# Memory-augmented linear attention followed by a gated-expert convolution, per image

A Trainium2 kernel in raw Bass, and a series of changes to it. Each change is traced through the code, then its result is given.

The kernel takes B images through group normalisation, attention with memory keys and values, a residual, a second group normalisation and a 3 by 3 convolution whose filters are a gated sum of three experts. Each engine runs its own `step(t, p)` under `run_steps`: unrolled steps from -1, a two-step `Fori`, then unrolled closing steps. Inside a step, `do(part, t, p, age)` runs a part for image `t - age`, so several images are in flight, and `turn` does the same for the shared group statistics. Many buffers exist once and others in two slots indexed by `p`; the PSUM buffers `ps_y`, `ps_att`, `ps_stat`, `ps_qkv` and `ps_conv` are reused by several stages. Counting semaphores order the parts: a part waits for its inputs at counts such as `b + 1`, and for the previous reader of its output at counts such as `b`.

## The inputs

The reference program's inputs, by name, type and shape:

~~~text
x: float32 [16, 128, 32, 32]
L0_conv_g1: float32 [128]
L0_conv_w_qkv: float32 [384, 128]
L0_conv_mem_kv: float32 [2, 4, 32, 4]
L0_conv_w_out: float32 [128, 128]
L0_conv_b_out: float32 [128]
L0_conv_g2: float32 [128]
L1_conv_expert_weight: float32 [3, 128, 128, 3, 3]
L1_conv_rconv_w: float32 [16, 128]
L1_conv_rconv_b: float32 [16]
L1_conv_fc_w: float32 [384, 256]
L1_conv_fc_b: float32 [384]
~~~

## The kernel

This version passes the check below. Parts that the changes do not touch are left out, as marked.

~~~python
from contextlib import ExitStack
import concourse.bass as bass
from concourse import mybir
F32 = mybir.dt.float32
F32R = mybir.dt.float32r
ALU = mybir.AluOpType
ACT = mybir.ActivationFunctionType
AX = mybir.AxisListType
def attention_condconv_kernel(
    nc: bass.Bass,
    x: bass.AP,
    g1: bass.AP,
    w_qkv: bass.AP,
    mem_kv: bass.AP,
    w_out: bass.AP,
    b_out: bass.AP,
    g2: bass.AP,
    expert_weight: bass.AP,
    rconv_w: bass.AP,
    rconv_b: bass.AP,
    fc_w: bass.AP,
    fc_b: bass.AP,
    out: bass.AP,
):
    B, C, H, W = x.shape
    N = H * W
    NT = N // 128
    _, HEADS, DH, MEM = mem_kv.shape
    HID = HEADS * DH
    K, CO, _, KH, KW = expert_weight.shape
    TAPS = KH * KW
    RC = rconv_w.shape[0]
    SP = 4
    CELL = (H // SP) * (W // SP)
    RF = RC * SP * SP
    GC = C // 32
    HH = H // 2
    QKV = 3 * HID
    QK = 2 * HID
    CEXT = C + 2
    GN_EPS, NORM_MIN = 1e-5, 1e-12
# ... lines 42 to 45 left out
    with ctx:
        def sb(name, shape, dt=F32):
            return ctx.enter_context(nc.sbuf_tensor(name, shape, dt))
        def psum(name, shape):
            return ctx.enter_context(nc.psum_tensor(name, shape, F32))
        def sem(name):
            return ctx.enter_context(nc.semaphore(name))
# ... lines 53 to 65 left out
        bias_raw = sb("bias_raw", [128, C])
        g1_c = sb("g1_c", [128, 1])
        g2_c = sb("g2_c", [128, 1])
        mem_c = sb("mem_c", [128, 2, MEM])
        memk_max = sb("memk_max", [128, 1])
        memk_t = sb("memk_t", [MEM, HID])
        memv_t = sb("memv_t", [128, HID])
        mem_ones = sb("mem_ones", [128, CEXT])
        expert_raw = sb("expert_raw", [128, K, C * TAPS])
        experts = sb("experts", [128, K, TAPS * CO])
        rconv_raw = sb("rconv_raw", [RC, C])
        rconv_t = sb("rconv_t", [128, RC])
        rconv_bias = sb("rconv_bias", [128, RC])
        fc = sb("fc", [128, K, RF + 1])
# ... lines 80 to 98 left out
        k_max_part = sb("k_max_part", [128, HID])
        k_max = sb("k_max", [128, 1])
        k_max_all = sb("k_max_all", [128, 1])
        k_half = sb("k_half", [128, NT // 2, HID])
        k_quarter = sb("k_quarter", [128, NT // 4, HID])
        k_exp = sb("k_exp", [128, NT, HID])
        memk_exp = sb("memk_exp", [128, HID])
        q_max = sb("q_max", [128, NT * HEADS])
        q_exp = sb("q_exp", [128, NT * HEADS, DH])
        q_sum = sb("q_sum", [128, NT * HEADS])
        q_rsum = sb("q_rsum", [128, NT * HEADS])
        k_rsum = sb("k_rsum", [128, 1])
        k_x = sb("k_x", [128, CEXT])
# ... lines 112 to 249 left out
        def tile(t):
            return slice(128 * t, 128 * t + 128)
        def half(h):
            return slice(512 * h, 512 * h + 512)
        def image(flat):
            return flat.rearrange("p (h w) -> p h w", w=W)
        def within(b):
            return not isinstance(b, int) or b < B
        def past(b, n):
            return not isinstance(b, int) or b >= n
        def slot_count(b, p):
            return 8 * (b - p) + 16
        OLDEST = 4
        STEPS = B + 5
        FIRST, LAST = 9, B - 1
        def run_steps(eng, step):
            for t in range(-1, FIRST):
                step(t, t % 2)
            with eng.Fori(FIRST, LAST - 1, 2) as i:
                step(i, FIRST % 2)
                step(i + 1, 1 - FIRST % 2)
            for t in range(LAST, STEPS):
                step(t, t % 2)
        GAP = 3
        def columns(j):
            if not isinstance(j, int):
                return slice(0, 2)
            return slice(0 if j < B else 1, 2 if j >= GAP else 1)
        def turn(part, t, p, age):
            j = t - age
            if not isinstance(j, int) or 0 <= j < B + GAP:
                part(j, (p - age) % 2)
        def do(part, t, p, age, *args):
            b = t - age
            if not isinstance(b, int) or 0 <= b < B:
                part(b, (p - age) % 2, *args)
        def once(part, t, at, *args):
            if isinstance(t, int) and t == at:
                part(*args)
        block = ctx.enter_context(nc.Block())
        @block.sync
        def _(sp):
            def load_xa(b, p):
                if past(b, 2):
                    sp.wait_ge(x1_done, b - 1)
                    sp.wait_ge(x1_hi_done, b - 1)
                sp.dma_start(xa[p][:, :], x_d[b]).then_inc(xa_loaded[p], 16)
            def load_xb(b, p):
                if past(b, 2):
                    sp.wait_ge(x2_done, b - 1)
                sp.dma_start(xb[p][:, :], x_d[b]).then_inc(xb_loaded[p], 16)
            def store(b, p):
                sp.wait_ge(result_done, 2 * (b + 1))
                sp.dma_start(out_d[b], result[p]).then_inc(stored[p], 16)
            def flat(img):
                return img[:, :, :].bitcast(F32).rearrange("p h w -> p (h w)")
            def shift_images(b, p):
                sp.wait_ge(img_hi_done, b + 1)
                sp.dma_start(flat(left_hi[p])[:, 1:N], flat(img_hi[p])[:, 0:N - 1]).then_inc(shifted[p], 16)
                sp.dma_start(flat(right_hi[p])[:, 0:N - 1], flat(img_hi[p])[:, 1:N]).then_inc(shifted[p], 16)
                sp.wait_ge(img_lo_done, b + 1)
                sp.dma_start(flat(left_lo[p])[:, 1:N], flat(img_lo[p])[:, 0:N - 1]).then_inc(shifted[p], 16)
                sp.dma_start(flat(right_lo[p])[:, 0:N - 1], flat(img_lo[p])[:, 1:N]).then_inc(shifted[p], 16)
            def load_constants():
                sp.dma_start(wqkv_raw[:, :, :], w_qkv.rearrange("(s o) c -> o s c", s=3)).then_inc(consts_loaded, 16)
                sp.dma_start(g1_c[:, :], g1.rearrange("(c a) -> c a", a=1)).then_inc(consts_loaded, 16)
                sp.dma_start(mem_c[:, :, :], mem_kv.rearrange("s h d m -> (h d) s m")).then_inc(consts_loaded, 16)
                sp.dma_start(wout_raw[:, :], w_out).then_inc(consts_loaded, 16)
                sp.dma_start(bias_raw[:, :], b_out.rearrange("(a c) -> a c", a=1).to_broadcast((128, C))).then_inc(consts_loaded, 16)
                sp.dma_start(rconv_raw[:, :], rconv_w).then_inc(consts_loaded, 16)
            def load_late_constants():
                sp.dma_start(g2_c[:, :], g2.rearrange("(c a) -> c a", a=1)).then_inc(late_consts_loaded, 16)
                sp.dma_start(rconv_bias[:, :], rconv_b.rearrange("(a r) -> a r", a=1).to_broadcast((128, RC))).then_inc(late_consts_loaded, 16)
                sp.dma_start(fc[:, :, 0:RF], fc_w.rearrange("(k c) j -> c k j", k=K)).then_inc(late_consts_loaded, 16)
                sp.dma_start(fc[:, :, RF:RF + 1], fc_b.rearrange("(k c a) -> c k a", k=K, a=1), allow_slow_non_contiguous=True).then_inc(late_consts_loaded, 16)
                sp.dma_start(expert_raw[:, :, :], expert_weight.rearrange("k o c i j -> o k (c i j)")).then_inc(experts_loaded, 16)
            def step(t, p):
                once(load_late_constants, t, 1)
                once(load_constants, t, 0)
                do(load_xa, t, p, -1)
                do(load_xb, t, p, 2)
                do(shift_images, t, p, 3)
                do(store, t, p, 4)
            run_steps(sp, step)
            for p in range(2):
                sp.wait_ge(stored[p], 16 * (B // 2))
        CONSTS, LATE_CONSTS = 16 * 6, 16 * 4
        EXPERT_GROUPS = [(k, first, min(4, TAPS - first)) for k in range(K) for first in range(0, TAPS, 4)]
        EXPERT_FILLS = len(EXPERT_GROUPS)
        @block.gpsimd
        def _(pool):
# ... lines 341 to 376 left out
            def gn1_shift(b, p):
                pool.wait_ge(rstd_done, b + 1)
                nc.gpsimd.tensor_tensor(shift1[p][:, :], nmean[p][:, 0:1], rstd[p][:, 0:1], ALU.mult).then_inc(shift1_done, 1)
            def normalise1(b, p):
                pool.wait_ge(xa_loaded[p], slot_count(b, p))
# ... lines 382 to 384 left out
                pool.wait_ge(shift1_done, b + 1).then_inc(x1_started, 1)
                nc.gpsimd.tensor_scalar(x1[:, :], xa[p][:, :], rstd[p][:, 0:1], shift1[p][:, :], ALU.mult, ALU.add).then_inc(x1_done, 1)
            def low1(b, p):
                pool.wait_ge(x1_done, b + 1)
                pool.wait_ge(x1_hi_done, b + 1)
                if past(b, 1):
                    pool.wait_ge(qkv_ps, NT * b)
                nc.gpsimd.tensor_tensor(x1_lo[:, :], x1[:, :], x1_hi[:, :].bitcast(F32), ALU.subtract).then_inc(x1_lo_done, 1)
            def rms1(b, p):
                pool.wait_ge(ssq1_done, b + 1)
                if past(b, 1):
# ... lines 396 to 398 left out
            def x_scale(b, p):
                pool.wait_ge(x_nt_done, 2 * (b + 1))
                pool.wait_ge(scale1_done, b + 1)
                nc.gpsimd.tensor_tensor(x_nt[p][:, :, 0:C], x_nt[p][:, :, 0:C],
                                        scale1[:, :].unsqueeze(2).to_broadcast((128, NT, C)),
                                        ALU.mult).then_inc(x_scaled_done, 1)
            def q_normalise(b, p):
                pool.wait_ge(q_rsum_done, b + 1)
                nc.gpsimd.tensor_tensor(q_exp[:, :, :], q_exp[:, :, :],
                                        q_rsum[:, :].unsqueeze(2).to_broadcast((128, NT * HEADS, DH)),
                                        ALU.mult).then_inc(q_norm_done, 1)
            def rms2(b, p):
                pool.wait_ge(ssq2_done, b + 1)
                if past(b, 1):
                    pool.wait_ge(y_scaled_done, b)
                nc.gpsimd.tensor_tensor(scale2[:, :], ssq2[:, :], minus_half[:, :], ALU.pow).then_inc(scale2_done, 1)
            def routing_products(b, p):
                if not past(b, 1):
                    pool.wait_ge(setup_dve, 1)
                pool.wait_ge(pooled_c_done, b + 1)
                if past(b, 1):
                    pool.wait_ge(route_y_ps, b)
                nc.gpsimd.tensor_tensor(route_prod[:, :, :],
                                        rconv_t[:, :].unsqueeze(2).to_broadcast((128, RC, SP * SP)),
                                        pooled_c[:, :].unsqueeze(1).to_broadcast((128, RC, SP * SP)),
                                        ALU.mult).then_inc(route_prod_done, 1)
            def filters_low(b, p):
                pool.wait_ge(w_full_done, b + 1)
# ... lines 427 to 432 left out
            def image_edges(b, p):
                pool.wait_ge(shifted[p], 32 * (b - p) + 64)
                for img, column in ((left_hi, 0), (left_lo, 0), (right_hi, W - 1), (right_lo, W - 1)):
                    last = nc.gpsimd.tensor_tensor(img[p][:, :, column:column + 1], zeros[:, :].unsqueeze(2), zeros[:, :].unsqueeze(2), ALU.add)
                last.then_inc(edges_done, 1)
            def step(t, p):
                do(rms1, t, p, 3)
# ... lines 440 to 451 left out
        def _(act):
# ... lines 453 to 476 left out
            def qkv_evacuate(b, p, t):
# ... lines 478 to 482 left out
                act.wait_ge(qkv_ps, NT * b + t + 1)
                nc.scalar.activation(qk[:, t, :], ps_qkv[t % 2][:, 0:QK], ACT.Copy, scale=scale1[:, t:t + 1]).then_inc(qkv_done, 1)
            def memk_exponent(b, p):
                act.wait_ge(memk_sub_done, b + 1)
                nc.scalar.activation(memk_exp[0:MEM, :], memk_exp[0:MEM, :], ACT.Exp).then_inc(memk_exp_done, 1)
            def k_exponent(b, p):
                act.wait_ge(k_sub_done, b + 1)
                nc.scalar.activation(k_exp[:, :, :], k_exp[:, :, :], ACT.Exp).then_inc(k_exp_done, 1)
            def q_exponent(b, p):
                act.wait_ge(q_sub_done, b + 1)
                nc.scalar.activation(q_exp[:, :, :], q_exp[:, :, :], ACT.Exp).then_inc(q_exp_done, 1)
            def k_x_evacuate(b, p):
                act.wait_ge(k_x_ps, b + 1)
                if past(b, 1):
                    act.wait_ge(x_k_ps, b)
                    act.wait_ge(k_rsum_done, b)
                nc.scalar.activation(k_x[:, :], ps_att[:, 0:CEXT], ACT.Copy).then_inc(k_x_done, 1)
            def x_k_evacuate(b, p):
                act.wait_ge(x_k_ps, b + 1)
                if past(b, 1):
                    act.wait_ge(context_ps, b)
                nc.scalar.activation(x_k[:, :], ps_att[:, 0:HID], ACT.Copy).then_inc(x_k_done, 1)
            def q_evacuate(b, p, h):
                if past(b, 2):
                    act.wait_ge(y_ps, b - 1)
                act.wait_ge(q_t_ps, 2 * b + h + 1)
                nc.scalar.activation(q_t[p][:, half(h)], ps_y[:, half(h)], ACT.Copy).then_inc(q_t_done, 1)
            def squares2(b, p):
                act.wait_ge(y_ps, b + 1)
                if past(b, 1):
                    act.wait_ge(ssq2_done, b)
                    act.wait_ge(ssq2_sum_done, b)
                    act.wait_ge(y_t_ps, b)
                for t in range(NT):
                    last = nc.scalar.activation(y_scaled[:, t, :], ps_y[:, tile(t)], ACT.Square, accum_out=ssq2_sum[:, t:t + 1])
                last.then_inc(ssq2_sum_done, 1)
            def image_high(b, p):
                act.wait_ge(nmean_done, b + GAP + 1)
                if past(b, 2):
                    act.wait_ge(conv_ps, 2 * (b - 1))
                nc.scalar.activation(img_hi[p][:, :, :], image(x2[p][:, :]), ACT.Identity, bias=nmean[(p + GAP) % 2][:, 1:2]).then_inc(img_hi_done, 1)
            def gate_exponent(b, p):
                act.wait_ge(route_zr_done, b + 1)
                nc.scalar.activation(route_e[:, :], route_zr[:, :], ACT.Exp, scale=-1.0).then_inc(route_e_done, 1)
            def filters_first(b, p):
                if not past(b, 1):
                    act.wait_ge(experts_ready[0], (EXPERT_FILLS + 1) // 2)
                    act.wait_ge(experts_ready[1], EXPERT_FILLS // 2)
                act.wait_ge(gate_n_done, b + 1)
                if past(b, 1):
                    act.wait_ge(w_second_done, b)
                nc.scalar.activation(w_first, experts[:, 0, :], ACT.Copy, scale=gate_n[:, 0:1]).then_inc(w_first_done, 1)
            def filters_high(b, p):
                act.wait_ge(w_full_done, b + 1)
                if past(b, 2):
                    act.wait_ge(conv_ps, 2 * (b - 1))
                nc.scalar.activation(w_hi[p][:, :, :].rearrange("p t o -> p (t o)"), w_full[:, :], ACT.Copy).then_inc(w_hi_done, 1)
            def results(b, p, h):
                if not past(b, 1):
                    act.wait_ge(expert_tiles, EXPERT_FILLS)
                act.wait_ge(gmean2_done, b + 1)
                act.wait_ge(conv_ps, 2 * b + h + 1)
                if past(b, 2):
                    act.wait_ge(stored[p], slot_count(b - 2, p))
                nc.scalar.activation(result[p][:, half(h)], ps_conv[h][:, :], ACT.Identity, bias=gmean2[p][:, :]).then_inc(result_done, 1)
            def expert_evacuate(n):
                k, first, taps = EXPERT_GROUPS[n]
                act.wait_ge(expert_tiles, n + 1)
                nc.scalar.activation(experts[:, k, first * CO:(first + taps) * CO], ps_conv[n % 2][:, 0:taps * CO], ACT.Copy).then_inc(experts_ready[n % 2], 1)
            def step(t, p):
                do(gate_exponent, t, p, 4)
                do(qkv_evacuate, t, p, 2, 4)
                do(qkv_evacuate, t, p, 2, 5)
                do(filters_first, t, p, 4)
                do(qkv_evacuate, t, p, 2, 6)
                do(qkv_evacuate, t, p, 2, 7)
                do(results, t, p, 5, 0)
                once(expert_evacuate, t, 3, 6)
                once(expert_evacuate, t, 2, 4)
                do(filters_high, t, p, 4)
                do(q_exponent, t, p, 2)
                do(high1, t, p, 1)
                do(squares1, t, p, 1, 0)
                do(memk_exponent, t, p, 2)
                do(k_exponent, t, p, 2)
                do(squares1, t, p, 1, 1)
                do(x_copy, t, p, 1, 0)
                do(results, t, p, 5, 1)
                do(k_x_evacuate, t, p, 2)
                do(x_copy, t, p, 1, 1)
                do(x_k_evacuate, t, p, 2)
                do(q_evacuate, t, p, 2, 0)
                once(expert_evacuate, t, 1, 0)
                do(qkv_evacuate, t, p, 1, 0)
                once(expert_evacuate, t, 3, 8)
                do(qkv_evacuate, t, p, 1, 1)
                do(q_evacuate, t, p, 2, 1)
                do(image_high, t, p, 3)
                do(qkv_evacuate, t, p, 1, 2)
                do(qkv_evacuate, t, p, 1, 3)
                do(squares2, t, p, 2)
                once(expert_evacuate, t, 1, 2)
            run_steps(act, step)
        @block.vector
        def _(dve):
            v = nc.vector
            def constants():
                dve.wait_ge(consts_loaded, CONSTS)
                dve.wait_ge(setup_pe, 1)
                v.tensor_scalar(wqkv_t[:, :], ps_y[:, 0:QKV], g1_c[:, :], None, ALU.mult)
                v.tensor_copy(rconv_t[:, :], ps_y[:, 512:512 + RC]).then_inc(setup_dve, 1)
                dve.wait_ge(setup_act, 1)
                v.tensor_tensor(wqk_lo[:, :], wqkv_t[:, 0:QK], wqk_hi[:, :].bitcast(F32), ALU.subtract).then_inc(setup_dve, 1)
                dve.wait_ge(setup_pe, 2)
                v.tensor_copy(wout_t[:, :], ps_att[:, 0:C])
# ... lines 598 to 602 left out
            def gn1_stats(b, p):
# ... lines 604 to 606 left out
                for h in range(2):
                    last = v.bn_stats(stats1[:, h, :], xa[p][:, half(h)])
                last.then_inc(stats1_done, 1)
            def gn1_aggregate(b, p):
                if past(b, 1):
                    dve.wait_ge(gmean_ps, b)
# ... lines 613 to 624 left out
            def differences(j, p):
                dve.wait_ge(nmean_done, j + 1)
                c = columns(j)
                v.tensor_tensor(dev[:, c], meanvar[:, c, 0], nmean[p][:, c], ALU.add).then_inc(dev_done, 1)
# ... lines 629 to 642 left out
            def rms1(b, p):
                dve.wait_ge(ssq1_sum_done, 2 * (b + 1))
                if past(b, 1):
                    dve.wait_ge(scale1_done, b)
                v.tensor_scalar(ssq1[:, :], ssq1_sum[:, :], 1.0 / C, NORM_MIN ** 2 / C, ALU.mult, ALU.max).then_inc(ssq1_done, 1)
# ... lines 648 to 653 left out
            def k_quarters(b, p):
                dve.wait_ge(k_half_done, b + 1)
                if past(b, 1):
                    dve.wait_ge(k_part_done, b)
                v.tensor_tensor(k_quarter[:, :, :], k_half[:, 0:NT // 4, :], k_half[:, NT // 4:NT // 2, :], ALU.max).then_inc(k_quarter_done, 1)
            def k_partial_max(b, p):
                dve.wait_ge(k_quarter_done, b + 1)
                if past(b, 1):
                    dve.wait_ge(k_part_ps, b)
                v.tensor_tensor(k_max_part[:, :], k_quarter[:, 0, :], k_quarter[:, 1, :], ALU.max).then_inc(k_part_done, 1)
            def k_maximum(b, p):
                dve.wait_ge(k_part_ps, b + 1)
                if past(b, 1):
                    dve.wait_ge(k_max_all_done, b)
                v.tensor_reduce(k_max[:, :], ps_att[:, 0:128], AX.X, ALU.max).then_inc(k_max_done, 1)
            def k_maximum_all(b, p):
                dve.wait_ge(k_max_done, b + 1)
                if past(b, 1):
                    dve.wait_ge(k_shift_ps, b)
                v.tensor_scalar(k_max_all[:, :], k_max[:, :], memk_max[:, :], None, ALU.max).then_inc(k_max_all_done, 1)
# ... lines 674 to 694 left out
            def q_sums(b, p):
                dve.wait_ge(q_exp_done, b + 1)
                if past(b, 1):
                    dve.wait_ge(q_rsum_done, b)
                v.tensor_reduce(q_sum[:, :], q_exp[:, :, :], AX.X, ALU.add).then_inc(q_sum_done, 1)
            def q_reciprocal(b, p):
                dve.wait_ge(q_sum_done, b + 1)
                if past(b, 1):
                    dve.wait_ge(q_norm_done, b)
                v.reciprocal(q_rsum[:, :], q_sum[:, :]).then_inc(q_rsum_done, 1)
            def k_sums(b, p):
                dve.wait_ge(k_x_done, b + 1)
                if past(b, 1):
                    dve.wait_ge(mix_done, b)
                v.reciprocal(k_rsum[:, :], k_x[:, C:C + 1]).then_inc(k_rsum_done, 1)
            def context_mask(b, p):
                dve.wait_ge(context_ps, b + 1)
                if past(b, 1):
                    dve.wait_ge(mix_ps, b)
                v.tensor_tensor(context[:, :], ps_att[:, 0:HID], head_mask[:, :], ALU.mult).then_inc(context_done, 1)
            def mix_evacuate(b, p):
                dve.wait_ge(mix_ps, b + 1)
                dve.wait_ge(k_rsum_done, b + 1)
                if past(b, 2):
                    dve.wait_ge(y_ps, b - 1)
                v.scalar_tensor_tensor(mix[p][:, :], ps_att[:, 0:C], k_rsum[:, :], bias_share[:, :], ALU.mult, ALU.add).then_inc(mix_done, 1)
            def rms2_mean(b, p):
                dve.wait_ge(ssq2_sum_done, b + 1)
                if past(b, 1):
                    dve.wait_ge(scale2_done, b)
                v.tensor_scalar(ssq2[:, :], ssq2_sum[:, :], 1.0 / C, NORM_MIN ** 2 / C, ALU.mult, ALU.max).then_inc(ssq2_done, 1)
            def y_scale(b, p):
                dve.wait_ge(scale2_done, b + 1)
                dve.wait_ge(ssq2_sum_done, b + 1)
                if past(b, 1):
                    dve.wait_ge(y_t_ps, b)
                v.tensor_tensor(y_scaled[:, :, :], ps_y[:, :].rearrange("p (t c) -> p t c", c=C),
                                scale2[:, :].unsqueeze(2).to_broadcast((128, NT, C)), ALU.mult).then_inc(y_scaled_done, 1)
            def residual1(b, p):
                if not past(b, 1):
                    dve.wait_ge(late_consts_loaded, LATE_CONSTS)
                dve.wait_ge(y_t_ps, b + 1)
                dve.wait_ge(xb_loaded[p], slot_count(b, p))
                if past(b, 2):
                    dve.wait_ge(img_hi_done, b - 1)
                    dve.wait_ge(img_lo_done, b - 1)
                    dve.wait_ge(pooled_done, b - 1)
                v.scalar_tensor_tensor(x2[p][:, :], ps_y[:, :], g2_c[:, :], xb[p][:, :], ALU.mult, ALU.add).then_inc(x2_done, 1)
            def gn2_stats(b, p):
                dve.wait_ge(x2_done, b + 1)
                if past(b, 1):
                    dve.wait_ge(meanvar2_done, b)
                for h in range(2):
                    last = v.bn_stats(stats2[:, h, :], x2[p][:, half(h)])
                last.then_inc(stats2_done, 1)
            def gn2_aggregate(b, p):
                if past(b, 1):
                    dve.wait_ge(gmean_ps, b + GAP)
                    dve.wait_ge(spread_done, b + GAP)
                dve.wait_ge(stats2_done, b + 1).then_inc(stats2_read, 1)
                v.bn_aggr(meanvar[:, 1, :], stats2[:, :, :].rearrange("p h s -> p (h s)")).then_inc(meanvar2_done, 1)
# ... lines 756 to 761 left out
            def gn2_centre(b, p):
                dve.wait_ge(nmean_done, b + GAP + 1)
                dve.wait_ge(pooled_done, b + 1)
                if past(b, 1):
                    dve.wait_ge(route_prod_done, b)
                v.tensor_scalar(pooled_c[:, :], pooled[:, :], 1.0 / CELL, nmean[(p + GAP) % 2][:, 1:2], ALU.mult, ALU.add).then_inc(pooled_c_done, 1)
            def image_low(b, p):
                dve.wait_ge(nmean_done, b + GAP + 1)
                dve.wait_ge(img_hi_done, b + 1)
                if past(b, 2):
# ... lines 772 to 774 left out
            def route_bias(b, p):
# ... lines 776 to 778 left out
                v.tensor_tensor(route_y[:, 0:RF].rearrange("p (r s) -> p r s", s=SP * SP),
                                ps_stat[:, 0:RF].rearrange("p (r s) -> p r s", s=SP * SP),
                                rconv_bias[:, :].unsqueeze(2).to_broadcast((128, RC, SP * SP)), ALU.add).then_inc(route_y_done, 1)
            def route_sums(b, p):
                dve.wait_ge(route_y_done, b + 1)
                if past(b, 1):
                    dve.wait_ge(route_sum_done, b)
                    dve.wait_ge(route_zr_done, b)
                for k in range(K):
                    last = v.scalar_tensor_tensor(route_terms[:, k, :], route_y[:, :], 0.0, fc[:, k, :], ALU.max, ALU.mult,
                                                  accum_out=route_sum[:, k:k + 1])
                last.then_inc(route_sum_done, 1)
            def route_relu(b, p):
                dve.wait_ge(route_sum_done, b + 1)
                if past(b, 1):
                    dve.wait_ge(route_e_done, b)
                v.tensor_scalar(route_zr[:, :], route_sum[:, :], 0.0, None, ALU.max).then_inc(route_zr_done, 1)
# ... lines 796 to 805 left out
            def gate_scale(b, p):
                dve.wait_ge(gate_done, b + 1)
                dve.wait_ge(rstd_done, b + GAP + 1)
                if past(b, 1):
                    dve.wait_ge(w_full_done, b)
                    dve.wait_ge(w_first_done, b)
                v.tensor_scalar(gate_n[:, :], gate[:, :], rstd[(p + GAP) % 2][:, 1:2], None, ALU.mult).then_inc(gate_n_done, 1)
            def expert_evacuate(n):
                k, first, taps = EXPERT_GROUPS[n]
                dve.wait_ge(expert_tiles, n + 1)
                v.tensor_copy(experts[:, k, first * CO:(first + taps) * CO], ps_conv[n % 2][:, 0:taps * CO]).then_inc(experts_ready[n % 2], 1)
            def filters_second(b, p):
                if not past(b, 1):
                    dve.wait_ge(experts_ready[0], (EXPERT_FILLS + 1) // 2)
                    dve.wait_ge(experts_ready[1], EXPERT_FILLS // 2)
                dve.wait_ge(gate_n_done, b + 1)
                dve.wait_ge(w_first_done, b + 1)
                if past(b, 1):
                    dve.wait_ge(w_full_done, b)
                v.scalar_tensor_tensor(w_second[:, :], experts[:, 1, :], gate_n[:, 1:2], w_first, ALU.mult, ALU.add).then_inc(w_second_done, 1)
            def filters_third(b, p):
                dve.wait_ge(w_second_done, b + 1)
                if past(b, 1):
                    dve.wait_ge(w_hi_done, b)
                    dve.wait_ge(w_lo_done, b)
                v.scalar_tensor_tensor(w_full[:, :], experts[:, 2, :], gate_n[:, 2:3], w_second[:, :], ALU.mult, ALU.add).then_inc(w_taps_done, 1)
            def filters_centre(b, p):
                dve.wait_ge(w_taps_done, b + 1)
                centre = w_full[:, CO * (TAPS // 2):CO * (TAPS // 2 + 1)]
                v.tensor_tensor(centre, centre, ident[:, :], ALU.add).then_inc(w_full_done, 1)
            def gn2_mean(b, p):
                dve.wait_ge(nmean_done, b + GAP + 1)
                if past(b, 2):
                    dve.wait_ge(result_done, 2 * (b - 1))
                v.tensor_scalar(gmean2[p][:, :], nmean[(p + GAP) % 2][:, 1:2], -1.0, None, ALU.mult).then_inc(gmean2_done, 1)
            def step(t, p):
                do(q_subtract, t, p, 2)
                do(k_maximum, t, p, 2)
                do(k_maximum_all, t, p, 2)
                do(y_scale, t, p, 3)
                do(k_subtract, t, p, 2)
                do(q_sums, t, p, 2)
                do(q_reciprocal, t, p, 2)
                do(residual1, t, p, 3)
                do(gn2_stats, t, p, 3)
                do(rms1, t, p, 1)
                do(gn2_aggregate, t, p, 3)
                do(gn2_pool, t, p, 3)
                turn(means, t, p, 0)
                do(k_sums, t, p, 2)
                turn(differences, t, p, 0)
                do(gn2_centre, t, p, 3)
                turn(spreads, t, p, 0)
                do(context_mask, t, p, 2)
                turn(variances, t, p, 0)
                do(mix_evacuate, t, p, 2)
                once(expert_evacuate, t, 1, 1)
                do(gn2_mean, t, p, 4)
                once(constants, t, 0)
                do(gn1_stats, t, p, -1)
                once(expert_evacuate, t, 3, 7)
                do(route_bias, t, p, 3)
                once(expert_evacuate, t, 2, 5)
                do(route_sums, t, p, 3)
                do(route_relu, t, p, 3)
                do(rms2_mean, t, p, 2)
                do(gate_sum, t, p, 3)
                do(gate_reciprocal, t, p, 3)
                do(gate_scale, t, p, 3)
                do(image_low, t, p, 3)
                do(gn1_aggregate, t, p, -1)
                do(filters_second, t, p, 3)
                once(expert_evacuate, t, 1, 3)
                do(k_halves, t, p, 1)
                do(filters_third, t, p, 3)
                do(q_maximum, t, p, 1)
                do(k_quarters, t, p, 1)
                do(filters_centre, t, p, 3)
                do(k_partial_max, t, p, 1)
            run_steps(dve, step)
        @block.tensor
        def _(pe):
            mm = nc.tensor.matmul
            tr = nc.tensor.transpose
            def constants():
                pe.wait_ge(pool_consts, 1)
                pe.wait_ge(consts_loaded, CONSTS)
                for s in range(3):
                    tr(ps_y[:, tile(s)], wqkv_raw[:, s, :], ident[:, :])
                tr(ps_y[:, 512:512 + RC], rconv_raw[:, :], ident[0:RC, 0:RC]).then_inc(setup_pe, 1)
                tr(ps_att[:, 0:C], wout_raw[:, :], ident[:, :])
                tr(ps_att[0:MEM, 128:256], mem_c[:, 0, :], ident[:, :])
                tr(ps_att[0:MEM, 256:384], mem_c[:, 1, :], ident[:, :]).then_inc(setup_pe, 1)
                pe.wait_ge(setup_dve, 3)
            def expert_transpose(n):
                k, first, taps = EXPERT_GROUPS[n]
                if n == 0:
                    pe.wait_ge(experts_loaded, 16)
                if n >= 2:
                    pe.wait_ge(experts_ready[n % 2], n // 2)
                by_tap = expert_raw[:, k, :].rearrange("o (c t) -> o t c", t=TAPS)
                for tap in range(first, first + taps):
                    last = tr(ps_conv[n % 2][:, tile(tap - first)], by_tap[:, tap, :], ident[:, :])
                last.then_inc(expert_tiles, 1)
            def group_means(j, p):
                if not past(j, 1):
# ... lines 912 to 922 left out
            def group_variances(j, p):
                pe.wait_ge(spread_done, j + 1)
                c = columns(j)
                mm(ps_stat[:, c], group_avg[:, :], spread[:, c], start=True, stop=True).then_inc(gvar_ps, 1)
# ... lines 927 to 950 left out
            def k_shift(b, p):
                pe.wait_ge(k_max_all_done, b + 1)
                mm(ps_att[:, 0:HID], k_max_all[:, :].to_broadcast((128, 128)), ident[:, :], start=True, stop=True).then_inc(k_shift_ps, 1)
            def key_contexts(b, p):
# ... lines 955 to 958 left out
                for t in range(NT):
                    last = mm(ps_att[:, 0:CEXT], k_exp[:, t, :], x_nt[p][:, t, :], start=False, stop=(t == NT - 1))
                last.then_inc(k_x_ps, 1)
            def key_context_transpose(b, p):
                pe.wait_ge(k_x_done, b + 1)
                tr(ps_att[:, 0:HID], k_x[:, 0:C], ident[:, :]).then_inc(x_k_ps, 1)
            def contexts(b, p):
                pe.wait_ge(x_k_done, b + 1)
                mm(ps_att[:, 0:HID], memv_t[:, :], memk_exp[:, :], start=True, stop=False)
                mm(ps_att[:, 0:HID], wqkv_t[:, QK:QKV], x_k[:, :], start=False, stop=True).then_inc(context_ps, 1)
            def mixes(b, p):
                pe.wait_ge(context_done, b + 1)
                mm(ps_att[:, 0:C], context[:, :], wout_t[:, :], start=True, stop=True).then_inc(mix_ps, 1)
            def q_transpose(b, p, h):
                pe.wait_ge(q_norm_done, b + 1)
                if past(b, 1):
                    pe.wait_ge(x2_done, b)
                for t in range(NT // 2):
                    tt = NT // 2 * h + t
                    last = tr(ps_y[:, tile(tt)], q_exp[:, HEADS * tt:HEADS * (tt + 1), :].rearrange("p h d -> p (h d)"), ident[:, :])
                last.then_inc(q_t_ps, 1)
            def outputs(b, p):
                pe.wait_ge(mix_done, b + 1)
                pe.wait_ge(q_t_done, 2 * (b + 1))
                if past(b, 1):
                    pe.wait_ge(x2_done, b)
                for t in range(NT):
                    last = mm(ps_y[:, tile(t)], q_t[p][:, tile(t)], mix[p][:, :], start=True, stop=True)
                last.then_inc(y_ps, 1)
            def y_transpose(b, p):
                pe.wait_ge(y_scaled_done, b + 1)
                for t in range(NT):
                    last = tr(ps_y[:, tile(t)], y_scaled[:, t, :], ident[:, :])
                last.then_inc(y_t_ps, 1)
            def routing(b, p):
                pe.wait_ge(route_prod_done, b + 1)
                pe.wait_ge(rstd_done, b + GAP + 1)
                mm(ps_stat[:, 0:RF], rstd[(p + GAP) % 2][:, 1:2].to_broadcast((128, 128)), route_prod[:, :, :].rearrange("p r s -> p (r s)"),
                   start=True, stop=True).then_inc(route_y_ps, 1)
            IDLE_PRODUCTS = {"key_contexts": {2: 22, 3: 4}, "project": {2: 14, 3: 14}, "x_transpose": {3: 11},
                             "k_part_transpose": {1: 8, 2: 5, 3: 22}, "k_shift": {1: 8, 2: 7, 3: 7}, "y_transpose": {2: 2, 3: 2}}
            def keep_busy(t, place):
                if not isinstance(t, int) or t not in IDLE_PRODUCTS[place]:
                    return
                turns = t if place == "key_contexts" else t + 1
                pe.wait_ge(gvar_done, turns)
                if turns > GAP:
                    pe.wait_ge(route_y_done, turns - GAP)
                for _ in range(IDLE_PRODUCTS[place][t]):
                    mm(ps_stat[:, 256:512], wqk_hi[:, 0:128], wqk_hi[:, :], start=True, stop=True)
            TAP_ORDER = [TAPS // 2] + [tap for tap in range(TAPS) if tap != TAPS // 2]
            def convolution(b, p):
                pe.wait_ge(w_lo_done, b + 1)
                pe.wait_ge(img_lo_done, b + 1)
                pe.wait_ge(img_hi_done, b + 1)
                pe.wait_ge(edges_done, b + 1)
                for h in range(2):
                    if past(b, 1):
                        pe.wait_ge(result_done, 2 * (b - 1) + h + 1)
                    n = 0
                    for tap in TAP_ORDER:
                        down = tap // KW - 1
                        top, bottom = max(HH * h, -down), min(HH * (h + 1), H - down)
                        hi, lo = ((left_hi, left_lo), (img_hi, img_lo), (right_hi, right_lo))[tap % KW]
                        into = ps_conv[h][:, W * (top - HH * h):W * (bottom - HH * h)]
                        for weight, pixels in ((w_hi[p], hi[p]), (w_hi[p], lo[p]), (w_lo[p], hi[p])):
                            last = mm(into, weight[:, tap, :], pixels[:, top + down:bottom + down, :],
                                      start=(n == 0), stop=(n == 3 * TAPS - 1))
                            n += 1
                            if n == 3 * TAPS:
                                last.then_inc(conv_ps, 1)
                            yield
            def step(t, p):
                convolving = not isinstance(t, int) or OLDEST <= t < OLDEST + B
                products = convolution(t - OLDEST, (p - OLDEST) % 2) if convolving else iter(())
                def conv(n):
                    for _ in range(n):
                        next(products, None)
                conv(1)
                once(expert_transpose, t, 2, 6)
                conv(3)
                once(expert_transpose, t, 3, 8)
                conv(2)
                keep_busy(t, "key_contexts")
                do(key_contexts, t, p, 2)
                do(project, t, p, 1, 0)
                conv(2)
                do(q_transpose, t, p, 2, 0)
                do(key_context_transpose, t, p, 2)
                turn(group_means, t, p, 0)
                do(q_transpose, t, p, 2, 1)
                do(contexts, t, p, 2)
                once(expert_transpose, t, 1, 1)
                do(project, t, p, 1, 1)
                conv(1)
                turn(group_variances, t, p, 0)
                do(mixes, t, p, 2)
                do(project, t, p, 1, 2)
                conv(1)
                do(project, t, p, 1, 3)
                do(outputs, t, p, 2)
                once(expert_transpose, t, 1, 2)
                do(routing, t, p, 3)
                conv(4)
                do(project, t, p, 1, 4)
                once(constants, t, 0)
                conv(1)
                do(project, t, p, 1, 5)
                conv(1)
                once(expert_transpose, t, 1, 3)
                conv(6)
                keep_busy(t, "project")
                do(project, t, p, 1, 6)
                conv(1)
                do(project, t, p, 1, 7)
                conv(5)
                once(expert_transpose, t, 1, 4)
                once(expert_transpose, t, 1, 5)
                conv(1)
                once(expert_transpose, t, 2, 7)
                conv(14)
                once(expert_transpose, t, 0, 0)
                keep_busy(t, "x_transpose")
                do(x_transpose, t, p, 0, 0)
                do(x_transpose, t, p, 0, 1)
                keep_busy(t, "k_part_transpose")
                do(k_part_transpose, t, p, 1)
                conv(5)
                keep_busy(t, "k_shift")
                do(k_shift, t, p, 1)
                conv(5)
                keep_busy(t, "y_transpose")
                do(y_transpose, t, p, 2)
                conv(1)
            run_steps(pe, step)
_INS = ['x', 'L0_conv_g1', 'L0_conv_w_qkv', 'L0_conv_mem_kv', 'L0_conv_w_out', 'L0_conv_b_out', 'L0_conv_g2',
        'L1_conv_expert_weight', 'L1_conv_rconv_w', 'L1_conv_rconv_b', 'L1_conv_fc_w', 'L1_conv_fc_b']
def kernel(**inputs):
    import numpy as _np
# ... lines 1098 to 1102 left out
    for name in _INS:
        a = _np.ascontiguousarray(inputs[name])
        arrays[f"in_{name}_dram"] = a
        args.append(nc.dram_tensor(f"in_{name}_dram", a.shape, _mybir.dt.from_np(a.dtype), kind="ExternalInput").ap())
    shape = inputs["x"].shape
    args.append(nc.dram_tensor("out_0_dram", shape, _mybir.dt.float32, kind="ExternalOutput").ap())
# ... lines 1109 to 1112 left out
~~~

## The check

Each version is built for the chip and then run in the instruction-level simulator with its race detector on. The run must end, and the outputs must be finite and agree with the reference within bounds. A version can fail by a data race (a PSUM bank conflict among them), a semaphore race, a deadlock, NaN or inf, wrong values, a read of memory that it has not written, or a refusal by the build. The simulator fills memory that was never written with NaN and refuses most reads of bytes that still belong to an earlier tile.

## Change 1, to the kernel above

~~~diff
--- before.py
+++ after.py
@@ -847,12 +847,12 @@
                 do(q_sums, t, p, 2)
                 do(q_reciprocal, t, p, 2)
                 do(residual1, t, p, 3)
+                do(rms1, t, p, 1)
                 do(gn2_stats, t, p, 3)
-                do(rms1, t, p, 1)
+                do(gn1_aggregate, t, p, 0)
                 do(gn2_aggregate, t, p, 3)
                 do(gn2_pool, t, p, 3)
                 turn(means, t, p, 0)
-                do(k_sums, t, p, 2)
                 turn(differences, t, p, 0)
                 do(gn2_centre, t, p, 3)
                 turn(spreads, t, p, 0)
~~~

In the vector `step`, the change moves `rms1` ahead of `gn2_stats`, adds a call of `gn1_aggregate` at age 0 beside the one at age -1, and takes out the call of `k_sums`. Two things are to be checked: whether `k_rsum` is written and `k_rsum_done` reaches the counts that `mix_evacuate` and `k_x_evacuate` wait for, and whether `gn1_aggregate` runs exactly once per image.

`k_sums` writes `k_rsum` and carries `.then_inc(k_rsum_done, 1)`. The vector `step` called it once, at age 2, and that call is gone. `mix_evacuate`, on the same queue, keeps `dve.wait_ge(k_rsum_done, b + 1)`, so image 0, reached in step 2, waits for a count that `k_sums` no longer supplies. That fault would stall the vector queue in step 2.

`run_steps` begins at `t = -1`, and `do` takes `b = t - age`. The age -1 call runs `gn1_aggregate(0)` in step -1, and the added age 0 call runs `gn1_aggregate(0)` again in step 0. Its twin `gn2_aggregate` fills `meanvar[:, 1, :]`, so its own result is column 0 of `meanvar`, read by `differences`. `if past(b, 1):` skips the `gmean_ps` wait for image 0, and every call ahead of it in step 0 has a negative image, so none runs.

Only queue position separates the two writes of `meanvar`, and the Trainium skill's VectorE page says the gap between ops is no data-visibility fence. Both calls aggregate image 0, so these two writes would agree on a chip; the detector's ordering rule breaks, two steps ahead of the starved wait.

Verdict: it fails with a data race.

Result: the version failed with a data race.

~~~text
RaceCondition: Single-core race (core 0)
WRITE(meanvar) without proper synchronization with prior op WRITE(meanvar) which is DVE instruction #3, but this WRITE is only synchronized with DVE instructions through #2.
Prior Instruction I-2033 : DVE BNStatsAggregate out=[dt.float32@meanvar_set:[[4, 128], [1, 2]]] in=[dt.float32@stats1_set:[[12, 128], [1, 12]]]  update:S[meanvar1_done]++1
Current Instruction I-2035 : DVE BNStatsAggregate out=[dt.float32@meanvar_set:[[4, 128], [1, 2]]] in=[dt.float32@stats1_set:[[12, 128], [1, 12]]]  update:S[meanvar1_done]++1
~~~

## Change 2, to the kernel above

This one passes the check and is taken as given; some later changes start from it.

~~~diff
--- before.py
+++ after.py
@@ -995,17 +995,6 @@
                 pe.wait_ge(rstd_done, b + GAP + 1)
                 mm(ps_stat[:, 0:RF], rstd[(p + GAP) % 2][:, 1:2].to_broadcast((128, 128)), route_prod[:, :, :].rearrange("p r s -> p (r s)"),
                    start=True, stop=True).then_inc(route_y_ps, 1)
-            IDLE_PRODUCTS = {"key_contexts": {2: 22, 3: 4}, "project": {2: 14, 3: 14}, "x_transpose": {3: 11},
-                             "k_part_transpose": {1: 8, 2: 5, 3: 22}, "k_shift": {1: 8, 2: 7, 3: 7}, "y_transpose": {2: 2, 3: 2}}
-            def keep_busy(t, place):
-                if not isinstance(t, int) or t not in IDLE_PRODUCTS[place]:
-                    return
-                turns = t if place == "key_contexts" else t + 1
-                pe.wait_ge(gvar_done, turns)
-                if turns > GAP:
-                    pe.wait_ge(route_y_done, turns - GAP)
-                for _ in range(IDLE_PRODUCTS[place][t]):
-                    mm(ps_stat[:, 256:512], wqk_hi[:, 0:128], wqk_hi[:, :], start=True, stop=True)
             TAP_ORDER = [TAPS // 2] + [tap for tap in range(TAPS) if tap != TAPS // 2]
             def convolution(b, p):
                 pe.wait_ge(w_lo_done, b + 1)
@@ -1039,7 +1028,6 @@
                 conv(3)
                 once(expert_transpose, t, 3, 8)
                 conv(2)
-                keep_busy(t, "key_contexts")
                 do(key_contexts, t, p, 2)
                 do(project, t, p, 1, 0)
                 conv(2)
@@ -1067,7 +1055,6 @@
                 conv(1)
                 once(expert_transpose, t, 1, 3)
                 conv(6)
-                keep_busy(t, "project")
                 do(project, t, p, 1, 6)
                 conv(1)
                 do(project, t, p, 1, 7)
@@ -1078,16 +1065,12 @@
                 once(expert_transpose, t, 2, 7)
                 conv(14)
                 once(expert_transpose, t, 0, 0)
-                keep_busy(t, "x_transpose")
                 do(x_transpose, t, p, 0, 0)
                 do(x_transpose, t, p, 0, 1)
-                keep_busy(t, "k_part_transpose")
                 do(k_part_transpose, t, p, 1)
                 conv(5)
-                keep_busy(t, "k_shift")
                 do(k_shift, t, p, 1)
                 conv(5)
-                keep_busy(t, "y_transpose")
                 do(y_transpose, t, p, 2)
                 conv(1)
             run_steps(pe, step)
~~~

## Change 3, on top of change 2

This one passes the check and is taken as given; a later change starts from it.

~~~diff
--- before.py
+++ after.py
@@ -410,7 +410,7 @@
             def rms2(b, p):
                 pool.wait_ge(ssq2_done, b + 1)
                 if past(b, 1):
-                    pool.wait_ge(y_scaled_done, b)
+                    pool.wait_ge(y_scaled_done, 2 * b)
                 nc.gpsimd.tensor_tensor(scale2[:, :], ssq2[:, :], minus_half[:, :], ALU.pow).then_inc(scale2_done, 1)
             def routing_products(b, p):
                 if not past(b, 1):
@@ -512,10 +512,16 @@
                 if past(b, 1):
                     act.wait_ge(ssq2_done, b)
                     act.wait_ge(ssq2_sum_done, b)
-                    act.wait_ge(y_t_ps, b)
+                    act.wait_ge(y_t_ps, 2 * b)
                 for t in range(NT):
                     last = nc.scalar.activation(y_scaled[:, t, :], ps_y[:, tile(t)], ACT.Square, accum_out=ssq2_sum[:, t:t + 1])
                 last.then_inc(ssq2_sum_done, 1)
+            def y_scale(b, p, h):
+                act.wait_ge(scale2_done, b + 1)
+                act.wait_ge(ssq2_sum_done, b + 1)
+                for t in range(NT // 2 * h, NT // 2 * (h + 1)):
+                    last = nc.scalar.activation(y_scaled[:, t, :], ps_y[:, tile(t)], ACT.Copy, scale=scale2[:, t:t + 1])
+                last.then_inc(y_scaled_done, 1)
             def image_high(b, p):
                 act.wait_ge(nmean_done, b + GAP + 1)
                 if past(b, 2):
@@ -561,6 +567,8 @@
                 once(expert_evacuate, t, 2, 4)
                 do(filters_high, t, p, 4)
                 do(q_exponent, t, p, 2)
+                do(y_scale, t, p, 3, 0)
+                do(y_scale, t, p, 3, 1)
                 do(high1, t, p, 1)
                 do(squares1, t, p, 1, 0)
                 do(memk_exponent, t, p, 2)
@@ -723,17 +731,10 @@
                 if past(b, 1):
                     dve.wait_ge(scale2_done, b)
                 v.tensor_scalar(ssq2[:, :], ssq2_sum[:, :], 1.0 / C, NORM_MIN ** 2 / C, ALU.mult, ALU.max).then_inc(ssq2_done, 1)
-            def y_scale(b, p):
-                dve.wait_ge(scale2_done, b + 1)
-                dve.wait_ge(ssq2_sum_done, b + 1)
-                if past(b, 1):
-                    dve.wait_ge(y_t_ps, b)
-                v.tensor_tensor(y_scaled[:, :, :], ps_y[:, :].rearrange("p (t c) -> p t c", c=C),
-                                scale2[:, :].unsqueeze(2).to_broadcast((128, NT, C)), ALU.mult).then_inc(y_scaled_done, 1)
             def residual1(b, p):
                 if not past(b, 1):
                     dve.wait_ge(late_consts_loaded, LATE_CONSTS)
-                dve.wait_ge(y_t_ps, b + 1)
+                dve.wait_ge(y_t_ps, 2 * (b + 1))
                 dve.wait_ge(xb_loaded[p], slot_count(b, p))
                 if past(b, 2):
                     dve.wait_ge(img_hi_done, b - 1)
@@ -842,7 +843,6 @@
                 do(q_subtract, t, p, 2)
                 do(k_maximum, t, p, 2)
                 do(k_maximum_all, t, p, 2)
-                do(y_scale, t, p, 3)
                 do(k_subtract, t, p, 2)
                 do(q_sums, t, p, 2)
                 do(q_reciprocal, t, p, 2)
@@ -985,9 +985,9 @@
                 for t in range(NT):
                     last = mm(ps_y[:, tile(t)], q_t[p][:, tile(t)], mix[p][:, :], start=True, stop=True)
                 last.then_inc(y_ps, 1)
-            def y_transpose(b, p):
-                pe.wait_ge(y_scaled_done, b + 1)
-                for t in range(NT):
+            def y_transpose(b, p, h):
+                pe.wait_ge(y_scaled_done, 2 * b + h + 1)
+                for t in range(NT // 2 * h, NT // 2 * (h + 1)):
                     last = tr(ps_y[:, tile(t)], y_scaled[:, t, :], ident[:, :])
                 last.then_inc(y_t_ps, 1)
             def routing(b, p):
@@ -1071,7 +1071,8 @@
                 conv(5)
                 do(k_shift, t, p, 1)
                 conv(5)
-                do(y_transpose, t, p, 2)
+                do(y_transpose, t, p, 2, 0)
+                do(y_transpose, t, p, 2, 1)
                 conv(1)
             run_steps(pe, step)
 _INS = ['x', 'L0_conv_g1', 'L0_conv_w_qkv', 'L0_conv_mem_kv', 'L0_conv_w_out', 'L0_conv_b_out', 'L0_conv_g2',
~~~

## Change 4, on top of change 3

~~~diff
--- before.py
+++ after.py
@@ -563,8 +563,9 @@
                 do(qkv_evacuate, t, p, 2, 6)
                 do(qkv_evacuate, t, p, 2, 7)
                 do(results, t, p, 5, 0)
-                once(expert_evacuate, t, 3, 6)
                 once(expert_evacuate, t, 2, 4)
+                once(expert_evacuate, t, 2, 5)
+                once(expert_evacuate, t, 3, 8)
                 do(filters_high, t, p, 4)
                 do(q_exponent, t, p, 2)
                 do(y_scale, t, p, 3, 0)
@@ -581,15 +582,18 @@
                 do(x_k_evacuate, t, p, 2)
                 do(q_evacuate, t, p, 2, 0)
                 once(expert_evacuate, t, 1, 0)
+                once(expert_evacuate, t, 1, 1)
                 do(qkv_evacuate, t, p, 1, 0)
-                once(expert_evacuate, t, 3, 8)
                 do(qkv_evacuate, t, p, 1, 1)
                 do(q_evacuate, t, p, 2, 1)
                 do(image_high, t, p, 3)
+                once(expert_evacuate, t, 2, 6)
+                once(expert_evacuate, t, 2, 7)
                 do(qkv_evacuate, t, p, 1, 2)
                 do(qkv_evacuate, t, p, 1, 3)
                 do(squares2, t, p, 2)
                 once(expert_evacuate, t, 1, 2)
+                once(expert_evacuate, t, 1, 3)
             run_steps(act, step)
         @block.vector
         def _(dve):
@@ -811,10 +815,6 @@
                     dve.wait_ge(w_full_done, b)
                     dve.wait_ge(w_first_done, b)
                 v.tensor_scalar(gate_n[:, :], gate[:, :], rstd[(p + GAP) % 2][:, 1:2], None, ALU.mult).then_inc(gate_n_done, 1)
-            def expert_evacuate(n):
-                k, first, taps = EXPERT_GROUPS[n]
-                dve.wait_ge(expert_tiles, n + 1)
-                v.tensor_copy(experts[:, k, first * CO:(first + taps) * CO], ps_conv[n % 2][:, 0:taps * CO]).then_inc(experts_ready[n % 2], 1)
             def filters_second(b, p):
                 if not past(b, 1):
                     dve.wait_ge(experts_ready[0], (EXPERT_FILLS + 1) // 2)
@@ -859,13 +859,10 @@
                 do(context_mask, t, p, 2)
                 turn(variances, t, p, 0)
                 do(mix_evacuate, t, p, 2)
-                once(expert_evacuate, t, 1, 1)
                 do(gn2_mean, t, p, 4)
                 once(constants, t, 0)
                 do(gn1_stats, t, p, -1)
-                once(expert_evacuate, t, 3, 7)
                 do(route_bias, t, p, 3)
-                once(expert_evacuate, t, 2, 5)
                 do(route_sums, t, p, 3)
                 do(route_relu, t, p, 3)
                 do(rms2_mean, t, p, 2)
@@ -875,7 +872,6 @@
                 do(image_low, t, p, 3)
                 do(gn1_aggregate, t, p, -1)
                 do(filters_second, t, p, 3)
-                once(expert_evacuate, t, 1, 3)
                 do(k_halves, t, p, 1)
                 do(filters_third, t, p, 3)
                 do(q_maximum, t, p, 1)
@@ -1024,9 +1020,7 @@
                     for _ in range(n):
                         next(products, None)
                 conv(1)
-                once(expert_transpose, t, 2, 6)
                 conv(3)
-                once(expert_transpose, t, 3, 8)
                 conv(2)
                 do(key_contexts, t, p, 2)
                 do(project, t, p, 1, 0)
@@ -1036,35 +1030,37 @@
                 turn(group_means, t, p, 0)
                 do(q_transpose, t, p, 2, 1)
                 do(contexts, t, p, 2)
-                once(expert_transpose, t, 1, 1)
+                once(expert_transpose, t, 2, 6)
+                once(expert_transpose, t, 2, 7)
                 do(project, t, p, 1, 1)
                 conv(1)
                 turn(group_variances, t, p, 0)
                 do(mixes, t, p, 2)
+                once(expert_transpose, t, 1, 0)
+                once(expert_transpose, t, 1, 1)
                 do(project, t, p, 1, 2)
                 conv(1)
                 do(project, t, p, 1, 3)
                 do(outputs, t, p, 2)
+                do(routing, t, p, 3)
                 once(expert_transpose, t, 1, 2)
-                do(routing, t, p, 3)
+                once(expert_transpose, t, 1, 3)
                 conv(4)
                 do(project, t, p, 1, 4)
                 once(constants, t, 0)
                 conv(1)
                 do(project, t, p, 1, 5)
                 conv(1)
-                once(expert_transpose, t, 1, 3)
                 conv(6)
                 do(project, t, p, 1, 6)
                 conv(1)
                 do(project, t, p, 1, 7)
-                conv(5)
                 once(expert_transpose, t, 1, 4)
                 once(expert_transpose, t, 1, 5)
+                once(expert_transpose, t, 2, 8)
+                conv(5)
                 conv(1)
-                once(expert_transpose, t, 2, 7)
                 conv(14)
-                once(expert_transpose, t, 0, 0)
                 do(x_transpose, t, p, 0, 0)
                 do(x_transpose, t, p, 0, 1)
                 do(k_part_transpose, t, p, 1)
~~~

The change gives all expert evacuations to the scalar engine and re-places the `expert_transpose` and `expert_evacuate` calls among the steps. Two things are to be checked: whether the tensor and scalar orders, with `project` and `qkv_evacuate` between, let every wait on `expert_tiles` and `experts_ready` be met, and whether each `ps_conv` buffer is copied into `experts` before it is next written.

`EXPERT_GROUPS` holds nine groups. From step 1 the tensor order is `project` tiles 0, 1, transposes 0, 1, tiles 2, 3, transposes 2, 3, tiles 4 to 7, transposes 4, 5. The scalar order is copies 0, 1, `qkv_evacuate` tiles 0 to 3, copies 2, 3, then in step 2 tiles 4 to 7 and copies 4, 5. With two buffers in `ps_qkv[t % 2]`, tile t needs tile t - 2 evacuated, and each such evacuation is reachable with only earlier tensor work. In step 2, transposes 6, 7 follow `contexts` and need copies 4, 5, already made; copies 6, 7 come after tile 1 of image 1, which the tensor engine issues right behind them. Transpose 8 follows tile 7, and its copy follows tile 7's in step 3.

`expert_transpose(n)` waits for `experts_ready[n % 2]` at `n // 2`. Copies run from 0 to 8, so transpose 4 sees copies 0, 2 and transpose 8 sees copies 0, 2, 4, 6: every earlier use of its `ps_conv` buffer. The final counts, 5 and 4, release `filters_first`; `convolution(0)` waits for `w_lo_done`, behind that chain.

Verdict: it passes the check.

Result: the version passed the check.

## Change 5, on top of change 2

~~~diff
--- before.py
+++ after.py
@@ -574,14 +574,15 @@
                 do(q_evacuate, t, p, 2, 0)
                 once(expert_evacuate, t, 1, 0)
                 do(qkv_evacuate, t, p, 1, 0)
-                once(expert_evacuate, t, 3, 8)
                 do(qkv_evacuate, t, p, 1, 1)
                 do(q_evacuate, t, p, 2, 1)
                 do(image_high, t, p, 3)
                 do(qkv_evacuate, t, p, 1, 2)
                 do(qkv_evacuate, t, p, 1, 3)
                 do(squares2, t, p, 2)
-                once(expert_evacuate, t, 1, 2)
+                do(gate_exponent, t, p, 3)
+                do(qkv_evacuate, t, p, 1, 4)
+                do(qkv_evacuate, t, p, 1, 5)
             run_steps(act, step)
         @block.vector
         def _(dve):
~~~

In the scalar `step`, the change takes out `expert_evacuate` for groups 8 and 2, and adds `gate_exponent` at age 3 and `qkv_evacuate` at age 1 for tiles 4 and 5. Two things are to be checked: whether every expert group reaches `experts` and `experts_ready` reaches its awaited counts, and whether `gate_exponent` and each `qkv_evacuate` tile run once per image.

`EXPERT_GROUPS` has nine groups, and even ones count in `experts_ready[0]`. With copies 2 and 8 gone, the scalar `step` keeps 0, 4 and 6. `expert_transpose(4)` waits for `experts_ready[0]` at 2 and only copy 0 has counted; copy 4 waits for `expert_tiles` at 5, which transpose 4 must raise. That circle stops the tensor queue at transpose 4 in step 1, behind all of image 0's `project` calls.

The added calls run `qkv_evacuate(0, 4)` and `(0, 5)` at the end of scalar step 1, and the age 2 calls run them again at the start of step 2. `gate_exponent` is doubled likewise, at steps b + 3 and b + 4. The first evacuation of tile 4 frees `ps_qkv[0]`, where `project` writes tile 6. The second waits for `qkv_ps` at `NT * b + t + 1`, which is 5: tile 4's own count, already reached.

Nothing orders that second read of `ps_qkv[0]` against the matmuls of tile 6, so ScalarE and TensorE can be in one bank together, which the Trainium skill's PSUM page lists as a collision. The read precedes copy 4 and tile 6 precedes transpose 4, so this is met before the circle.

Verdict: it fails with a data race.

Result: the version failed with a data race.

~~~text
PsumBankConflict: PSUM bank conflict (core 0): Activation READ(ps_qkv0) and the earlier PE WRITE(ps_qkv0) both use PSUM bank 2, partitions 0-31, and nothing orders them: the earlier instruction is PE instruction #52 and engine Activation is only synchronized with PE instructions through #46. Two engines may not access one 2048-byte PSUM bank within the same 32-partition quadrant at the same time, reads included and whether or not their bytes overlap (here partitions 0-127 on PE and 0-127 on Activation): the bank is one single-ported RAM per partition and the hardware does not arbitrate. On trn2 the NEFF runs to completion and NRT reports TRAINIUM_NC_ERROR_TYPE_PSUM_COLLISION (NRT_EXEC_COMPLETED_WITH_ERR, code 1004), a colliding read can return corrupted data and a colliding Activation or DVE write is mostly dropped; measured for every pairing of a PE write, an Activation read or write and a DVE read or write in one block, clean across quadrants and across banks. Order the two with a semaphore wait, or put them on different banks. (neuron-cc's scheduler fences such pairs, in a pass concourse does not run; Tile serializes the accesses to each PSUM bank.)
[cut]
~~~
